# A change to a kernel

A Trainium2 kernel in Tile for eight cores. Each change is traced through the code before it is run; then its result is given, and at the end why.

## The inputs

From the reference program:

~~~python
kernel_name = 'mk_conv_preact_d2_conv_nchw512_8a238e'
~~~

The reference program's inputs, by name, type and shape, before any split over the cores:

~~~text
x: bfloat16 [8, 512, 32, 32]
L0_conv_cv1_w: bfloat16 [512, 512, 1, 1]
L0_conv_cv1_bn: bfloat16 [4, 512]
L0_conv_cv2_w: bfloat16 [512, 1024, 1, 1]
L0_conv_cv2_bn: bfloat16 [4, 512]
L0_conv_m_cv1_w: bfloat16 [2, 256, 256, 3, 3]
L0_conv_m_cv1_bn: bfloat16 [2, 4, 256]
L0_conv_m_qkv_w: bfloat16 [2, 768, 256, 1, 1]
L0_conv_m_rw: bfloat16 [2, 1, 4, 64, 1, 32]
L0_conv_m_rh: bfloat16 [2, 1, 4, 64, 32, 1]
L0_conv_m_cv2_w: bfloat16 [2, 256, 256, 1, 1]
L0_conv_m_cv2_bn: bfloat16 [2, 4, 256]
L1_conv_conv: bfloat16 [512, 512, 1, 1]
L1_conv_S: bfloat16 [512, 16]
L1_conv_T: bfloat16 [512, 16]
~~~

## The kernel

This version passes the check below. Parts that the changes do not touch are left out, as marked.

~~~python
import functools
from contextlib import ExitStack
from concourse import mybir
from concourse.libnrt import (
    PhysicalAddress,
    get_dma_mask_from_physical,
    logical_to_physical_core_id,
)
BF = mybir.dt.bfloat16
F32 = mybir.dt.float32
ALU = mybir.AluOpType
ACTF = mybir.ActivationFunctionType
# ... lines 13 to 18 stand in the diff
        "L0_conv_m_cv1_w": ("hbm", "core_a", "core_b", None, None),
        "L0_conv_m_qkv_w": ("hbm", "core_a", "core_b", None, None),
        "L0_conv_m_cv2_w": ("hbm", "core_a", "core_b", None, None),
        "L0_conv_cv2_w": (None, ("core_a", "core_b", "hbm"), None, None),
        "L1_conv_conv": (None, ("core_a", "core_b"), None, None),
        "L1_conv_S": (("core_a", "core_b"), None),
    }
@functools.cache
def _to_rank0(node_id_4):
    phys = [logical_to_physical_core_id(lg, node_id_4, trn_type="TRN2") for lg in range(128)]
    plan = {}
    for lg, ps in enumerate(phys):
        r = lg % 8
        pd = phys[lg - r]
        plan[ps] = (r, pd, get_dma_mask_from_physical(ps, pd) if r else 0)
    return tuple(plan[p] for p in range(128))
def kernel(tc, ins, outs):
    with ExitStack() as es:
        _Kernel(tc, ins, outs[0], es).run()
class _Kernel:
    def __init__(self, tc, ins, out, es):
        self.tc, self.nc, self.ins, self.out, self.es = tc, tc.nc, ins, out, es
        nc = self.nc
        self.pe, self.act, self.dve, self.pool, self.sp = nc.tensor, nc.scalar, nc.vector, nc.gpsimd, nc.sync
        self.cst = es.enter_context(tc.sbuf_pool(name="cst", bufs=1))
        self.ovp = es.enter_context(tc.sbuf_pool(name="ovp", bufs=1))
        self.ov_at = 0
        self.wrk = es.enter_context(tc.sbuf_pool(name="wrk", bufs=2))
        self.psS = es.enter_context(tc.psum_pool(name="psS", bufs=2))
        self.psA = es.enter_context(tc.psum_pool(name="psA", bufs=1))
        self.psM = es.enter_context(tc.psum_pool(name="psM", bufs=2))
    def ct(self, shape, dt, name, tag=None):
        return self.cst.tile(shape, dt, name=name, tag=tag or name)
    def ov(self, shape, dt, name):
        t = self.ovp.tile(shape, dt, name=name, offset=self.ov_at)
        n = mybir.dt.size(dt)
        for d in shape[1:]:
            n *= d
        self.ov_at += (n + 31) // 32 * 32
        return t
    def wt(self, shape, dt, name, **k):
        return self.wrk.tile(shape, dt, name=name, tag=k.pop("tag", name), **k)
    def loads(self):
        ct, ins, sp, act = self.ct, self.ins, self.sp, self.act
        self.x = [ct([128, 1024], BF, f"x{c}") for c in range(4)]
        xin = ins["x"][0].rearrange("(c p) h w -> c p (h w)", p=128)
        self.bnr = self.ov([64, 128], BF, "bnr")
        self.w1n = self.ov([128, 4, 512], BF, "w1n")
        self.mw1n = self.ov([128, 1152], BF, "mw1n")
        self.qkvn = self.ov([128, 3, 128], BF, "qkvn")
        self.mw2n = self.ov([128, 128], BF, "mw2n")
        self.w2n = self.ov([128, 4, 128], BF, "w2n")
        self.wLn = self.ov([128, 4, 128], BF, "wLn")
        self.rwt = ct([128, 2, 2, 32], BF, "rwt")
        self.rht = ct([128, 2, 2, 32], BF, "rht")
        self.stt = self.ov([128, 5, 16], BF, "stt")
        pool = self.pool
        def ld(c):
            sp.dma_start(out=self.x[c][:], in_=xin[c])
        ld(0)
        ld(3)
        ld(1)
        sp.dma_start(out=self.mw1n[:], in_=ins["L0_conv_m_cv1_w"][0].rearrange("p i a b -> p (i a b)"))
        ld(2)
        sp.dma_start(out=self.w1n[:], in_=ins["L0_conv_cv1_w"].rearrange("(t p) i a b -> p t (i a b)", p=128))
        pool.dma_start(out=self.bnr[0:16], in_=ins["L0_conv_cv1_bn"].rearrange("a (t p) -> (a t) p", p=128))
        pool.dma_start(out=self.bnr[16:32], in_=ins["L0_conv_cv2_bn"].rearrange("a (t p) -> (a t) p", p=128))
        pool.dma_start(out=self.bnr[32:48], in_=ins["L0_conv_m_cv1_bn"].rearrange("n a (t p) -> (n a t) p", p=128))
        pool.dma_start(out=self.bnr[48:64], in_=ins["L0_conv_m_cv2_bn"].rearrange("n a (t p) -> (n a t) p", p=128))
        sp.dma_start(out=self.qkvn[:], in_=ins["L0_conv_m_qkv_w"][0].rearrange("(t p) i a b -> p t (i a b)", p=128))
        sp.dma_start(out=self.mw2n[:], in_=ins["L0_conv_m_cv2_w"][0].rearrange("p i a b -> p (i a b)"))
        for n in range(2):
            sp.dma_start(out=self.rwt[:, n], in_=ins["L0_conv_m_rw"][n, 0].rearrange("h d a f -> (h d) (a f)").rearrange("(t p) f -> p t f", p=128))
            sp.dma_start(out=self.rht[:, n], in_=ins["L0_conv_m_rh"][n, 0].rearrange("h d f a -> (h d) (f a)").rearrange("(t p) f -> p t f", p=128))
        sp.dma_start(out=self.stt[:, 0], in_=ins["L1_conv_S"][:, :])
        sp.dma_start(out=self.stt[:, 1:5], in_=ins["L1_conv_T"].rearrange("(t p) g -> p t g", p=128))
        sp.dma_start(out=self.wLn[:], in_=ins["L1_conv_conv"].rearrange("(t p) i a b -> p t (i a b)", p=128))
        sp.dma_start(out=self.w2n[:], in_=ins["L0_conv_cv2_w"].rearrange("(t p) i a b -> p t (i a b)", p=128))
    def constants(self):
        ct, pool, dve = self.ct, self.pool, self.dve
        self.identf = ct([128, 128], F32, "identf")
        self.ident = ct([128, 128], BF, "ident")
        pool.memset(self.identf[:], 1.0)
        pool.affine_select(out=self.identf[:], in_=self.identf[:], pattern=[[-1, 128]], base=0,
                           channel_multiplier=1, compare_op=ALU.is_equal, fill=0.0)
        pool.tensor_copy(self.ident[:], self.identf[:])
        self.gavg = ct([128, 128], F32, "gavg")
        pool.memset(self.gavg[:], 1.0 / 16.0)
        gv = self.gavg[:].rearrange("p (g s) -> p g s", s=16)
        pool.affine_select(out=gv, in_=gv, pattern=[[-16, 8], [0, 16]], base=0, channel_multiplier=1,
                           compare_op=ALU.is_ge, fill=0.0)
        pool.affine_select(out=gv, in_=gv, pattern=[[16, 8], [0, 16]], base=15, channel_multiplier=-1,
                           compare_op=ALU.is_ge, fill=0.0)
        self.onesf = ct([128, 128], F32, "onesf")
        pool.memset(self.onesf[:], 1.0)
        self.onesb = ct([128, 128], BF, "onesb")
        pool.memset(self.onesb[:], 1.0)
        self.warm = ct([128, 512], BF, "warm")
        pool.memset(self.warm[:], 0.0)
    def constants2(self):
        ct, pool = self.ct, self.pool
        self.yp = [[ct([128, 34, 34], BF, f"yp{n}{k}") for k in range(2)] for n in range(3)]
        for n in range(3):
            for k in range(2):
                self.border(self.yp[n][k])
        self.v = ct([128, 8, 4, 65], BF, "v")
        pool.memset(self.v[:, :, :, 64:65], 1.0)
        self.iota = self.ov([128, 512], F32, "l_iota")
        pool.iota(self.iota[:], pattern=[[1, 512]], base=0, channel_multiplier=0, allow_small_or_imprecise_dtypes=True)
        self.own = ct([128, 4], F32, "l_own")
        pool.iota(self.own[:], pattern=[[128, 4]], base=0, channel_multiplier=1, allow_small_or_imprecise_dtypes=True)
    def border(self, y):
# ... lines 131 to 139 stand in the diff
            for p in range(2):
                self.pool.tensor_tensor(self.rsum[n][:, p].rearrange("q (a b) -> q a b", b=32),
                                        self.rht[:, n, p, :].unsqueeze(2).to_broadcast([128, 32, 32]),
                                        self.rwt[:, n, p, :].unsqueeze(1).to_broadcast([128, 32, 32]), op=ALU.add)
    def bn_prep(self):
        ct, pe, dve, act = self.ct, self.pe, self.dve, self.act
        bnT = self.psM.tile([128, 64], BF, name="bnT", tag="m")
        pe.transpose(bnT[:], self.bnr[:], self.ident[0:64, 0:64])
        bn = ct([128, 64], F32, "bn")
        dve.tensor_copy(bn[:], bnT[:])
        self.bns = ct([128, 16], F32, "bns")
        self.bnb = ct([128, 16], F32, "bnb")
        self.hs = ct([128, 16], F32, "hs")
        self.hb = ct([128, 16], F32, "hb")
        var = ct([128, 16], F32, "bnv")
        bns, bnb = self.bns, self.bnb
        a = bn[:, 0:32].rearrange("p (s a t) -> p s a t", s=2, a=4)
        b = bn[:, 32:64].rearrange("p (s a t) -> p s a t", s=4, a=4)
        def v4(t):
            return t[:, 0:8].rearrange("p (s t) -> p s t", s=2), t[:, 8:16].rearrange("p (s t) -> p s t", s=4)
        va, vb = v4(var)
        dve.tensor_scalar_add(va, a[:, :, 3], 0.001)
        dve.tensor_scalar_add(vb, b[:, :, 3], 0.001)
        act.activation(var[:], var[:], ACTF.Sqrt)
        if True:
            dve.reciprocal(var[:], var[:])
            for src, (vv, ss, bb) in ((a, [v4(t)[0] for t in (var, bns, bnb)]), (b, [v4(t)[1] for t in (var, bns, bnb)])):
                dve.tensor_mul(ss, src[:, :, 0], vv)
                dve.tensor_mul(bb, src[:, :, 2], ss)
                dve.tensor_sub(bb, src[:, :, 1], bb)
            dve.tensor_scalar_mul(self.hs[:], bns[:], 0.5)
            dve.tensor_scalar_mul(self.hb[:], bnb[:], 0.5)
    def gn_coef(self, mom, k, name):
        dve, wt = self.dve, self.wt
        gp = self.psM.tile([128, k, 2], F32, name=f"gp{name}", tag="m")
        self.pe.matmul(gp[:].rearrange("p a b -> p (a b)"), lhsT=self.gavg[:], rhs=mom[:].rearrange("p a b -> p (a b)"),
                       start=True, stop=True)
        g = wt([128, k, 2], F32, f"g{name}")
        dve.tensor_copy(g[:], gp[:])
        v = wt([128, k], F32, f"v{name}")
        dve.tensor_mul(v[:], g[:, :, 0], g[:, :, 0])
        dve.tensor_sub(v[:], g[:, :, 1], v[:])
        dve.tensor_scalar(v[:], v[:], 0.0, 1e-5, op0=ALU.max, op1=ALU.add)
        self.act.activation(v[:], v[:], ACTF.Sqrt)
        rstd = wt([128, k], F32, f"rs{name}")
        dve.reciprocal(rstd[:], v[:])
        nb = wt([128, k], F32, f"nb{name}")
        dve.scalar_tensor_tensor(nb[:], g[:, :, 0], -1.0, rstd[:], op0=ALU.mult, op1=ALU.mult)
        return rstd, nb
    def gn1(self):
        dve, act, wt = self.dve, self.act, self.wt
        mv = wt([128, 4, 2], F32, "mv1")
        scr = wt([128, 1024], BF, "scr1", bufs=1)
        sq = wt([128, 2], F32, "sq1")
        act.activation(scr[:], self.x[3][:], ACTF.Square, accum_out=sq[:, 1:2])
        act.activation(scr[:], self.x[3][:], ACTF.Identity, accum_out=sq[:, 0:1])
        for c in range(3):
            st = wt([128, 2, 6], F32, f"st{c}")
            for h in range(2):
                dve.bn_stats(st[:, h], self.x[c][:, h * 512:(h + 1) * 512])
            dve.bn_aggr(mv[:, c], st[:].rearrange("p a b -> p (a b)"))
        m2 = wt([128, 3], F32, "m21")
# ... lines 202 to 207 left out
        self.share(0, self.g1, self.sh1)
        self.transposes([self.w1n[:, ot, it * 128:(it + 1) * 128] for it in range(4) for ot in range(4)],
                        self.w1T[:].rearrange("p a b o -> p (a b) o"), [dve])
        rs, nb = self.gn_coef(mv, 4, "n1")
        self.warm_up(6)
        self.xn = [self.ct([128, 1024], BF, f"xn{c}") for c in range(4)]
        for c in range(4):
            if c == 3:
                act.activation(self.xn[c][:], self.x[c][:], ACTF.Identity, scale=rs[:, c:c + 1], bias=nb[:, c:c + 1])
            else:
                dve.tensor_scalar(self.xn[c][:], self.x[c][:], rs[:, c:c + 1], nb[:, c:c + 1], op0=ALU.mult, op1=ALU.add)
    def transposes(self, blocks, dst, engs):
        for n, s in enumerate(range(0, len(blocks), 8)):
            b = blocks[s:s + 8]
            pt = self.psM.tile([128, 8, 128], BF, name="pt", tag="m")
            for k, ap in enumerate(b):
                self.pe.transpose(pt[:, k], ap, self.ident[:])
            e = engs[n % len(engs)]
            (self.act.copy if e is self.act else e.tensor_copy)(dst[:, s:s + len(b)], pt[:, 0:len(b)])
    def share(self, k, dst, src):
        cc = self.cc
        inc = cc.remote_dma_broadcast_einops(dst[:], src[:], remote_sem=cc.sems[k], repeat="R p f -> S p R f")
        cc.wait_inc(cc.sems[k], inc, acquire=[dst[:]])
    def l1_prep(self):
        ct, dve, act, pe, wt = self.ct, self.dve, self.act, self.pe, self.wt
        iota, own = self.iota, self.own
        stt = self.stt
        mx = ct([128, 5], F32, "l_mx")
        dve.tensor_reduce(mx[:], stt[:], axis=AX.X, op=ALU.max)
        e = ct([128, 5, 16], F32, "l_e")
        dve.tensor_tensor(e[:], stt[:], mx[:].unsqueeze(2).to_broadcast([128, 5, 16]), op=ALU.subtract)
        act.activation(e[:], e[:], ACTF.Exp)
        yield
        sm = ct([128, 5], F32, "l_sm")
        em = ct([128, 5], F32, "l_em")
        dve.tensor_reduce(sm[:], e[:], axis=AX.X, op=ALU.add)
        dve.tensor_reduce(em[:], e[:], axis=AX.X, op=ALU.max)
        gain = ct([128, 5], F32, "l_gain")
        dve.reciprocal(gain[:], sm[:])
        dve.tensor_mul(gain[:], gain[:], em[:])
        eq = ct([128, 5, 16], F32, "l_eq")
        dve.tensor_tensor(eq[:], e[:], em[:].unsqueeze(2).to_broadcast([128, 5, 16]), op=ALU.is_equal)
        dve.scalar_tensor_tensor(eq[:], eq[:], -1024.0, iota[:, 0:16].unsqueeze(1).to_broadcast([128, 5, 16]),
                                 op0=ALU.mult, op1=ALU.add)
        idx = ct([128, 5], F32, "l_idx")
        dve.tensor_reduce(idx[:], eq[:], axis=AX.X, op=ALU.min)
        dve.tensor_scalar_add(idx[:], idx[:], 1024.0)
        def row_bcast(cols, nt, dt, idm, on, name):
            dg = wt([128, 4, 128], dt, "dg")
            for t in range(nt):
                dve.tensor_scalar_mul(dg[:, t], idm[:], cols[:, t:t + 1])
            yield
            ps = self.psM.tile([128, nt * 128], F32, name="prow", tag="m")
            for t in range(nt):
                pe.matmul(ps[:, t * 128:(t + 1) * 128], lhsT=on[:], rhs=dg[:, t], start=True, stop=True)
            r = self.ov([128, nt * 128], F32, f"l_row{name}")
            dve.tensor_copy(r[:], ps[:])
            return r
        srow = yield from row_bcast(idx[:, 0:1], 1, F32, self.identf, self.onesf, "s")
        trow = yield from row_bcast(idx[:, 1:5], 4, F32, self.identf, self.onesf, "t")
        dve.scalar_tensor_tensor(trow[:], trow[:], 512.0, iota[:], op0=ALU.mult, op1=ALU.add)
        key = ct([128, 4], F32, "l_key")
# ... lines 270 to 282 stand in the diff
        wm = self.ov([128, 4, 128], BF, "l_wm")
        pm = self.ov([128, 4, 512], BF, "l_pm")
        for t in range(4):
            dve.scalar_tensor_tensor(wm[:, t], srow[:], idx[:, 1 + t:2 + t], self.wLn[:, t], op0=ALU.is_equal, op1=ALU.mult)
            dve.tensor_scalar(pm[:, t], iota[:], rr[:, t:t + 1], gain[:, 1 + t:2 + t], op0=ALU.is_equal, op1=ALU.mult)
            yield
        ps = self.psM.tile([128, 512], F32, name="pwl", tag="m")
        for t in range(4):
            pe.matmul(ps[:], lhsT=wm[:, t], rhs=pm[:, t], start=(t == 0), stop=(t == 3))
        dve.tensor_scalar_mul(self.sh3[:, 512:1024], ps[:], gain[:, 0:1])
        self.share(2, self.g3, self.sh3)
    def mw1(self, n, it, k, mt):
        return self.g1[:, mt * 4 + it * 2 + n, k * 128:(k + 1) * 128]
    def qkv(self, n, it, ot):
        return self.g2[:, (ot // 3) * 4 + it * 2 + n, (ot % 3) * 128:(ot % 3 + 1) * 128]
    def mw2(self, n, it, mt):
        return self.g2[:, mt * 4 + it * 2 + n, 384:512]
    def w2(self, it, mt):
# ... lines 301 to 346 stand in the diff
                               start=(it == 0), stop=(it == 1))
            if wh == 0:
                self.dve.tensor_copy(self.q[:, p, sl], ps[:])
            else:
                self.dve.tensor_add(self.k[:, p, sl], ps[:], self.rsum[n][:, p, sl])
    def vv(self, n, jp):
        ps = self.psM.tile([128, 2, 4, 64], F32, name="pv", tag="m")
        for jj in range(2):
            jt = 2 * jp + jj
            for half in range(2):
                for it in range(2):
                    self.pe.matmul(ps[:, jj, 2 * half:2 * half + 2].rearrange("p a b -> p (a b)"),
# ... lines 359 to 477 stand in the diff
        self.g1 = self.ov([128, 8, 1152], BF, "g1")
        self.g2 = ct([128, 8, 512], BF, "g2")
        self.g3 = ct([128, 8, 1024], BF, "g3")
        self.sh1 = self.ov([128, 1152], BF, "sh1")
        self.sh2 = self.ov([128, 512], BF, "sh2")
        self.sh3 = self.ov([128, 1024], BF, "sh3")
        self.loads()
        with tc.collective(replica_groups=ALL, shared_outs=[self.g1[:], self.g2[:], self.g3[:]], sems=3) as cc:
            self.cc = cc
            with tc.manual_schedule(engines={ET.PE, ET.Activation, ET.DVE}):
                self.compute()
        self.gather()
# ... lines 490 to 502 stand in the diff
        self.constants2()
        for h in range(2):
            for ot in (2, 3):
                self.cv1(ot, h)
# ... lines 507 to 581 stand in the diff
                if c == 2:
                    act.activation(x1n[c][:, sl], x1[c][:, sl], ACTF.Identity, scale=rs[:, c:c + 1], bias=nb[:, c:c + 1])
                elif c == 3:
                    self.pool.tensor_scalar(x1n[c][:, sl], x1[c][:, sl], rs[:, c:c + 1], nb[:, c:c + 1], op0=ALU.mult, op1=ALU.add)
                else:
                    dve.tensor_scalar(x1n[c][:, sl], x1[c][:, sl], rs[:, c:c + 1], nb[:, c:c + 1], op0=ALU.mult, op1=ALU.add)
        self.fin = [ct([128, 1024], BF, f"fin{m}", tag=f"z{m // 2}{m % 2}") for m in range(4)]
        pl = []
        for mt in range(4):
            if mt < 2:
# ... lines 592 to 599 stand in the diff
            for h in range(2):
                sl = slice(h * 512, (h + 1) * 512)
# ... lines 602 to 622 stand in the diff
        with tc.collective(replica_groups=ALL, shared_outs=[recv[:]], sems=4) as cc:
            for arm in tc.SwitchCoreId([ET.Pool, ET.SP, ET.Activation], n=128 if same else 512):
                par = arm.node_id_4 & 1
                rank, pd, mask = _to_rank0(par)[arm.pa.phys]
                pa = PhysicalAddress.from_phys(pd)
                if rank == 0:
                    cc.wait_entry_barrier(synchronizes=[recv[:]])
                    for m in range(4):
                        sp.dma_start(out=ov[m, :, 0], in_=fin[m][:])
                    n_inc = sum(_to_rank0(par)[logical_to_physical_core_id(arm.logical % 128 + s, par, trn_type="TRN2")][2].bit_count()
                                for s in range(1, 8))
                    for m in range(4):
                        cc.wait_inc(cc.sems[m], n_inc, acquire=[recv[:, m]])
                        (sp if m % 2 else act).dma_start(out=ov[m, :, 1:8], in_=recv[:, m])
                else:
                    for m in range(4):
                        cc.remote_dma(recv[:, m, rank - 1], fin[m][:], remote_sem=cc.sems[m], pid=pa.pnc,
                                      routing_id=pa.rid, dma_engine_mask=mask)
~~~

## The check

Each version is built for the chip and then run in the instruction-level simulator with its race detector on. The run must end, and the outputs must be finite and agree with the reference within bounds. A version can fail by a data race, a semaphore race, a deadlock, NaN or inf, wrong values, a read of memory that it has not written, or a refusal by the build. The simulator fills memory that was never written with NaN and refuses most reads of bytes that still belong to an earlier tile. Tile gives a tile its slot at its first write; tiles of one tag take their slots in the order in which the code first writes them, while other ready work may be reordered; a deadlock over slots is found when the kernel is built. The race detector takes semaphore waits and drains, with what follows from them, as order. Queue order serves between TensorE's matmuls and transposes, except in the row-tile case below; on another engine it does not order a compute instruction's write after an earlier compute instruction's read, whatever the distance. It also counts as data races, when nothing orders them, two engines on one PSUM bank and 32-partition quadrant, reads included; two matmuls from different row tiles of one tiling mode into one bank and quadrant; and two Pool instructions in which different Q7 cores both read or both write the same 16 partitions, the cores being counted from each operand's start partition. A wait on an engine's compute instruction covers its earlier compute instructions. Most reads of SBUF or PSUM bytes last written under another tensor's name are refused, padding included.

## Change 1, to the kernel above

~~~diff
--- before.py
+++ after.py
@@ -13,6 +13,7 @@
 AX = mybir.AxisListType
 ET = mybir.EngineType
 ALL = [list(range(8))]
+ICR = [(0, 12), (12, 12), (24, 8)]
 def input_shard_spec():
     return {
         "x": (("core_a", "core_b", "hbm"), None, None, None),
@@ -131,9 +132,9 @@
         self.pool.memset(y[:, 0:34:33, :], 0.0)
         self.pool.memset(y[:, 1:33, 0:34:33], 0.0)
     def warm_up(self, n):
-        ps = self.psA.tile([128, 2, 512], F32, name="pwu", tag="a")
+        ps = self.psA.tile([128, 512], F32, name="pwu", tag="a0")
         for _ in range(n):
-            self.pe.matmul(ps[:, 0], lhsT=self.warm[:, 0:128], rhs=self.warm[:], start=True, stop=True)
+            self.pe.matmul(ps[:], lhsT=self.warm[:, 0:128], rhs=self.warm[:], start=True, stop=True)
     def rel_pos(self):
         self.rsum = [self.ct([128, 2, 1024], BF, f"rsum{n}") for n in range(2)]
         for n in range(2):
@@ -270,13 +271,13 @@
         dve.scalar_tensor_tensor(key[:], idx[:, 1:5], 512.0, own[:], op0=ALU.mult, op1=ALU.add)
         rk = ct([128, 4], F32, "l_rk")
         for t in range(4):
-            scr = wt([128, 512], F32, "l_scr", tag="th")
+            scr = wt([128, 512], F32, "l_scr", tag="th", bufs=3)
             dve.tensor_scalar(scr[:], trow[:], key[:, t:t + 1], 0.0, op0=ALU.is_lt, op1=ALU.add, accum_out=rk[:, t:t + 1])
             yield
         rrow = yield from row_bcast(rk, 4, F32, self.identf, self.onesf, "r")
         rr = ct([128, 4], F32, "l_rr")
         for t in range(4):
-            scr = wt([128, 512], F32, "l_scr2", tag="hh")
+            scr = wt([128, 512], F32, "l_scr2", tag="hh", bufs=3)
             dve.scalar_tensor_tensor(scr[:], iota[:], rk[:, t:t + 1], rrow[:], op0=ALU.is_equal, op1=ALU.mult,
                                      accum_out=rr[:, t:t + 1])
             yield
@@ -301,46 +302,45 @@
         return self.g3[:, it, mt * 128:(mt + 1) * 128]
     def wL(self, it, mt):
         return self.g3[:, 2 * it, 512 + mt * 128:512 + (mt + 1) * 128]
-    def th_silu(self, dst, ps, si):
-        w = ps.shape[-1]
-        th = self.wt([128, 512], F32, "th")
-        hh = self.wt([128, 512], F32, "hh")
+    def silu_steps(self, ps, w, si, done):
+        th = self.wt([128, 512], F32, "th", bufs=3)
+        hh = self.wt([128, 512], F32, "hh", bufs=3)
         self.dve.tensor_scalar(hh[:, 0:w], ps, self.hs[:, si:si + 1], self.hb[:, si:si + 1], op0=ALU.mult, op1=ALU.add)
+        yield
         self.act.activation(th[:, 0:w], hh[:, 0:w], ACTF.Tanh)
-        self.dve.scalar_tensor_tensor(dst, th[:, 0:w], 1.0, hh[:, 0:w], op0=ALU.add, op1=ALU.mult)
-    def silu(self, dst, ps, si, tanh):
-        if tanh:
-            self.th_silu(dst, ps, si)
-        else:
-            self.act.activation(dst, ps, ACTF.Silu, bias=self.bnb[:, si:si + 1], scale=self.bns[:, si:si + 1])
-    def cv1(self, ot, h, tanh=False):
+        yield
+        done(th[:, 0:w], hh[:, 0:w])
+    def silu(self, dst, ps, si):
+        self.act.activation(dst, ps, ACTF.Silu, bias=self.bnb[:, si:si + 1], scale=self.bns[:, si:si + 1])
+    def cv1(self, ot, h):
         ps = self.psM.tile([128, 512], F32, name="pc1", tag="m")
         for it in range(4):
             self.pe.matmul(ps[:], lhsT=self.w1T[:, it, ot], rhs=self.xn[it][:, h * 512:(h + 1) * 512],
                            start=(it == 0), stop=(it == 3))
         if ot >= 2:
-            self.act.activation(self.yp[0][ot - 2][:, 1 + 16 * h:17 + 16 * h, 1:33],
-                                ps[:].rearrange("p (a b) -> p a b", b=32), ACTF.Silu,
-                                bias=self.bnb[:, ot:ot + 1], scale=self.bns[:, ot:ot + 1])
+            self.silu(self.yp[0][ot - 2][:, 1 + 16 * h:17 + 16 * h, 1:33], ps[:].rearrange("p (a b) -> p a b", b=32), ot)
         else:
-            self.silu(self.t1[ot][:, h * 512:(h + 1) * 512], ps[:], ot, tanh)
+            self.silu(self.t1[ot][:, h * 512:(h + 1) * 512], ps[:], ot)
     def conv(self, n, mt, r0, nr, tanh):
         y = self.yp[n]
         box = {}
         def mm(it, k):
             if "ps" not in box:
                 box["ps"] = self.psM.tile([128, 512], F32, name="pcv", tag="m")
-            ps = box["ps"]
+            ps = box["ps"][:, 0:nr * 32]
             dy, dx = k // 3, k % 3
-            self.pe.matmul(ps[:, 0:nr * 32], lhsT=self.mw1(n, it, k, mt),
-                           rhs=y[it][:, r0 + dy:r0 + dy + nr, dx:dx + 32],
+            self.pe.matmul(ps, lhsT=self.mw1(n, it, k, mt), rhs=y[it][:, r0 + dy:r0 + dy + nr, dx:dx + 32],
                            start=(it == 0 and k == 0), stop=(it == 1 and k == 8))
             if it == 1 and k == 8:
-                self.silu(self.z[n][mt][:, r0 * 32:(r0 + nr) * 32], ps[:, 0:nr * 32], 8 + 2 * n + mt, tanh)
+                dst = self.z[n][mt][:, r0 * 32:(r0 + nr) * 32]
+                if not tanh:
+                    return self.silu(dst, ps, 8 + 2 * n + mt)
+                return self.silu_steps(ps, nr * 32, 8 + 2 * n + mt, lambda th, hh: self.dve.scalar_tensor_tensor(
+                    dst, th, 1.0, hh, op0=ALU.add, op1=ALU.mult))
         return [(nr * 32 / 1950, functools.partial(mm, it, k)) for it in range(2) for k in range(9)]
-    def qk(self, n, p, h):
+    def qk(self, n, p, h, which=(0, 1)):
         sl = slice(h * 512, (h + 1) * 512)
-        for wh in range(2):
+        for wh in which:
             ps = self.psM.tile([128, 512], F32, name="pqk", tag="m")
             for it in range(2):
                 self.pe.matmul(ps[:], lhsT=self.qkv(n, it, 2 * wh + p), rhs=self.z[n][it][:, sl],
@@ -359,119 +359,180 @@
                                    lhsT=self.z[n][it][:, jt * 128:(jt + 1) * 128], rhs=self.qkv(n, it, 4 + half),
                                    start=(it == 0), stop=(it == 1))
         self.dve.tensor_copy(self.v[:, 2 * jp:2 * jp + 2, :, 0:64], ps[:])
-    def cv2_rhs(self, it, h):
+    def cv2_rhs(self, it, c):
+        r0, nr = ICR[c]
         if it < 2:
-            return self.t1[it][:, h * 512:(h + 1) * 512]
-        return self.yp[(it - 2) // 2][it % 2][:, 1 + 16 * h:17 + 16 * h, 1:33]
-    def cv2_part(self, mt, h):
+            return self.t1[it][:, r0 * 32:(r0 + nr) * 32]
+        return self.yp[(it - 2) // 2][it % 2][:, 1 + r0:1 + r0 + nr, 1:33]
+    def cv2_mm(self, ps, mt, it, c):
+        self.pe.matmul(ps, lhsT=self.w2(it, mt), rhs=self.cv2_rhs(it, c), start=(it == 0), stop=(it == 7))
+    def cv2(self, mt, c):
         box = {}
+        w = ICR[c][1] * 32
         def mm(it):
             if it == 0:
                 box["ps"] = self.psM.tile([128, 512], F32, name="pc2", tag="m")
-            self.pe.matmul(box["ps"][:], lhsT=self.w2(it, mt), rhs=self.cv2_rhs(it, h), start=(it == 0), stop=(it == 5))
+            self.cv2_mm(box["ps"][:, 0:w], mt, it, c)
+            if it == 7:
+                return self.cv2_steps(box["ps"][:, 0:w], mt, c)
+        return [(w / 1950, functools.partial(mm, it)) for it in range(8)]
+    def cv2_part(self, mt, c):
+        box = {}
+        w = ICR[c][1] * 32
+        sl = slice(ICR[c][0] * 32, ICR[c][0] * 32 + w)
+        def mm(it):
+            if it == 0:
+                box["ps"] = self.psM.tile([128, 512], F32, name="pc2", tag="m")
+            self.pe.matmul(box["ps"][:, 0:w], lhsT=self.w2(it, mt), rhs=self.cv2_rhs(it, c), start=(it == 0), stop=(it == 5))
             if it == 5:
-                self.dve.tensor_copy(self.acc[mt][:, h * 512:(h + 1) * 512], box["ps"][:])
-        return [(0.263, functools.partial(mm, it)) for it in range(6)]
-    def cv2_fin(self, mt, h, tanh):
-        sl = slice(h * 512, (h + 1) * 512)
-        ps = self.psM.tile([128, 512], F32, name="pc3", tag="m")
-        for it in (6, 7):
-            self.pe.matmul(ps[:], lhsT=self.w2(it, mt), rhs=self.cv2_rhs(it, h), start=(it == 6), stop=(it == 7))
-        u = self.wt([128, 512], F32, "u")
-        self.dve.tensor_add(u[:], ps[:], self.acc[mt][:, sl])
-        sv = self.wt([128, 512], F32, "sv")
-        self.silu(sv[:], u[:], 4 + mt, tanh)
-        self.x1_stats(mt, h, sv)
-    def x1_stats(self, mt, h, sv, sq_dve=False):
-        sl = slice(h * 512, (h + 1) * 512)
-        x1 = self.acc[mt]
-        self.dve.scalar_tensor_tensor(x1[:, sl], sv[:], 1.0, self.x[mt][:, sl], op0=ALU.mult, op1=ALU.add,
-                                      accum_out=self.sums[:, mt, 0, h:h + 1])
+                self.dve.tensor_copy(self.x1[mt][:, sl], box["ps"][:, 0:w])
+        return [(w / 1950, functools.partial(mm, it)) for it in range(6)]
+    def cv2_fin(self, mt, c):
+        box = {}
+        w = ICR[c][1] * 32
+        sl = slice(ICR[c][0] * 32, ICR[c][0] * 32 + w)
+        def mm(it):
+            if it == 6:
+                box["ps"] = self.psM.tile([128, 512], F32, name="pc3", tag="m")
+            self.pe.matmul(box["ps"][:, 0:w], lhsT=self.w2(it, mt), rhs=self.cv2_rhs(it, c), start=(it == 6), stop=(it == 7))
+            if it == 7:
+                u = self.wt([128, 512], F32, "u")
+                self.dve.tensor_add(u[:, 0:w], box["ps"][:, 0:w], self.x1[mt][:, sl])
+                return self.cv2_steps(u[:, 0:w], mt, c)
+        return [(w / 1950, functools.partial(mm, it)) for it in (6, 7)]
+    def cv2_steps(self, ps, mt, c):
+        def done(th, hh):
+            sv = self.wt([128, 512], F32, "sv")
+            self.dve.scalar_tensor_tensor(sv[:, 0:ps.shape[-1]], th, 1.0, hh, op0=ALU.add, op1=ALU.mult)
+            self.x1_sum(mt, c, sv)
+        yield from self.silu_steps(ps, ps.shape[-1], 4 + mt, done)
+        yield
+        self.x1_sq(mt, c)
+    def x1_sum(self, mt, c, sv):
+        r0, nr = ICR[c]
+        sl = slice(r0 * 32, (r0 + nr) * 32)
+        self.dve.scalar_tensor_tensor(self.x1[mt][:, sl], sv[:, 0:nr * 32], 1.0, self.x[mt][:, sl], op0=ALU.mult,
+                                      op1=ALU.add, accum_out=self.sums[:, mt, 0, c:c + 1])
+    def x1_sq(self, mt, c, dve=False):
+        r0, nr = ICR[c]
+        x1 = self.x1[mt][:, r0 * 32:(r0 + nr) * 32]
         scr = self.wt([128, 512], BF, "sqs")
-        acc = self.sums[:, mt, 1, h:h + 1]
-        if sq_dve:
-            self.dve.scalar_tensor_tensor(scr[:], x1[:, sl], 1.0, x1[:, sl], op0=ALU.mult, op1=ALU.mult, accum_out=acc)
+        acc = self.sums[:, mt, 1, c:c + 1]
+        if dve:
+            self.dve.scalar_tensor_tensor(scr[:, 0:nr * 32], x1, 1.0, x1, op0=ALU.mult, op1=ALU.mult, accum_out=acc)
         else:
-            self.act.activation(scr[:], x1[:, sl], ACTF.Square, accum_out=acc)
-    def attention(self, n, pre, fill, plan):
+            self.act.activation(scr[:, 0:nr * 32], x1, ACTF.Square, accum_out=acc)
+    def advance(self):
+        for t in list(self.tasks):
+            if next(t, self) is self:
+                self.tasks.remove(t)
+    def spend(self, fill, us):
+        while fill and us > 0:
+            c, f = fill.pop(0)
+            g = f()
+            us -= c
+            if g is not None:
+                self.tasks.append(g)
+        return us
+    def drain(self, fill, gap=1.0):
+        while fill or self.tasks:
+            self.advance()
+            self.spend(fill, gap)
+    def attention(self, n, pre, fills):
         pe, act, dve = self.pe, self.act, self.dve
         q, k, v = self.q, self.k, self.v
-        steps = [(h, p, jt) for h in range(2) for p in range(2) for jt in range(8)]
-        ps_of, a_of = {}, {}
+        steps = [(c, p, jt) for c in range(3) for p in range(2) for jt in range(8)]
+        a_of = {}
         self.ao = {}
-        pav = {}
+        acc = {}
         def S(s):
-            h, p, jt = steps[s]
+            c, p, jt = steps[s]
+            r0, nr = ICR[c]
+            w = nr * 32
             ps = self.psS.tile([128, 2, 512], F32, name="pss", tag="s")
             for e in range(2):
-                pe.matmul(ps[:, e], lhsT=k[e * 64:(e + 1) * 64, p, jt * 128:(jt + 1) * 128],
-                          rhs=q[e * 64:(e + 1) * 64, p, h * 512:(h + 1) * 512], start=True, stop=True)
-            a = self.wt([128, 2, 512], BF, "a", bufs=4)
-            act.activation(a[:], ps[:], ACTF.Exp, scale=0.125)
+                pe.matmul(ps[:, e, 0:w], lhsT=k[e * 64:(e + 1) * 64, p, jt * 128:(jt + 1) * 128],
+                          rhs=q[e * 64:(e + 1) * 64, p, r0 * 32:r0 * 32 + w], start=True, stop=True)
+            a = self.wt([128, 2, 384], BF, "a", bufs=4)
+            act.activation(a[:, :, 0:w], ps[:, :, 0:w], ACTF.Exp, scale=0.125)
             a_of[s] = a
         def AV(s):
-            h, p, jt = steps[s]
+            c, p, jt = steps[s]
+            nb = ICR[c][1] // 4
             if jt == 0:
-                pav[0] = self.psA.tile([128, 2, 512], F32, name="pav", tag="a")
+                acc[0] = [self.psA.tile([128, 512], F32, name="pav", tag=f"a{l}") for l in range(2)]
             a = a_of.pop(s)
-            for ib in range(4):
+            for ib in range(nb):
                 for e in range(2):
-                    c0 = ((ib % 2) * 2 + e) * 65
-                    pe.matmul(pav[0][:, ib // 2, c0:c0 + 65], lhsT=a[:, e, ib * 128:(ib + 1) * 128],
-                              rhs=v[:, jt, 2 * p + e, :], start=(jt == 0 and ib % 2 == 0 and e == 0), stop=(jt == 7),
-                              skip_group_check=True)
+                    c0 = (ib * 2 + e) * 65
+                    for l in range(2):
+                        pe.matmul(acc[0][l][:, c0:c0 + 65], lhsT=a[l * 64:(l + 1) * 64, e, ib * 128:(ib + 1) * 128],
+                                  rhs=v[l * 64:(l + 1) * 64, jt, 2 * p + e, :], start=(jt == 0 and c0 == 0), stop=(jt == 7),
+                                  skip_group_check=True)
             if jt == 7:
+                w = nb * 130
                 if p == 0:
-                    self.ao[h] = self.wt([128, 4, 256], BF, "ao")
-                for bk in range(2):
-                    pv4 = pav[0][:, bk, 0:260].rearrange("p (a b) -> p a b", b=65)
-                    rc = self.wt([128, 4, 1], F32, "rc")
-                    dve.reciprocal(rc[:], pv4[:, :, 64:65])
-                    dve.tensor_mul(self.ao[h][:, 2 * bk:2 * bk + 2, p * 128:(p + 1) * 128].rearrange("p a (e d) -> p a e d", d=64),
-                                   pv4[:, :, 0:64].rearrange("p (a e) d -> p a e d", e=2),
-                                   rc[:].rearrange("p (a e) o -> p a e o", e=2).to_broadcast([128, 2, 2, 64]))
-        debt = 0.0
+                    self.ao[c] = self.wt([128, 3, 256], BF, "ao")
+                sm = self.wt([128, 390], F32, "av1")
+                dve.tensor_copy(sm[:, 0:w], acc[0][0][:, 0:w])
+                dve.tensor_add(sm[:, 0:w], sm[:, 0:w], acc[0][1][:, 0:w])
+                s3 = sm[:, 0:w].rearrange("p (a b) -> p a b", b=65)
+                rc = self.wt([128, 6, 1], F32, "rc")
+                dve.reciprocal(rc[:, 0:2 * nb], s3[:, :, 64:65])
+                dve.tensor_mul(self.ao[c][:, 0:nb, p * 128:(p + 1) * 128].rearrange("p a (e d) -> p a e d", d=64),
+                               s3[:, :, 0:64].rearrange("p (a e) d -> p a e d", e=2),
+                               rc[:, 0:2 * nb].rearrange("p (a e) o -> p a e o", e=2).to_broadcast([128, nb, 2, 64]))
         N = len(steps)
-        for f in pre.get(0, []):
-            f()
+        def ahead(s):
+            for f in pre.get(s, []):
+                g = f()
+                if g is not None:
+                    self.tasks.append(g)
+        ahead(0)
         S(0)
         for s in range(N):
-            for f in pre.get(s + 1, []):
-                f()
+            ahead(s + 1)
             if s + 1 < N:
                 S(s + 1)
             if s >= 1:
                 AV(s - 1)
-            debt += plan
-            while debt > 0 and fill:
-                c, f = fill.pop(0)
-                f()
-                debt -= c
+            self.advance()
+            for a, b, fill in fills:
+                if a <= s <= b and ((s - a) % 2 == 1 or s == b):
+                    self.spend(fill, 1e9 if s == b else sum(c for c, _ in fill) * 2 / (b - s + 2))
         AV(N - 1)
-    def epi_T(self, h):
+    def epi(self, n, c):
+        r0, nr = ICR[c]
+        w, nb = nr * 32, nr // 4
+        aoT = self.wt([128, 2, 384], BF, "aoT")
         for p in range(2):
-            self.epi_T1(h, p)
-    def epi_T1(self, h, p):
-        if p == 0:
-            self.aoT = self.wt([128, 2, 512], BF, "aoT")
-        if True:
-            pt = self.psM.tile([128, 512], BF, name="pat", tag="m")
-            for ib in range(4):
-                self.pe.transpose(pt[:, ib * 128:(ib + 1) * 128], self.ao[h][:, ib, p * 128:(p + 1) * 128], self.ident[:])
-            self.dve.tensor_copy(self.aoT[:, p], pt[:])
-    def epi_M(self, n, h):
+            pt = self.psM.tile([128, 384], BF, name="pat", tag="m")
+            for ib in range(nb):
+                self.pe.transpose(pt[:, ib * 128:(ib + 1) * 128], self.ao[c][:, ib, p * 128:(p + 1) * 128], self.ident[:])
+            self.dve.tensor_copy(aoT[:, p, 0:w], pt[:, 0:w])
+            yield
+        pend = []
+        def finish(mt):
+            def done(th, hh):
+                zs = self.wt([128, 384], BF, "zs")
+                self.dve.scalar_tensor_tensor(zs[:, 0:w], th, 1.0, hh, op0=ALU.add, op1=ALU.mult)
+                self.dve.tensor_add(self.yp[n + 1][mt][:, 1 + r0:1 + r0 + nr, 1:33], self.yp[n][mt][:, 1 + r0:1 + r0 + nr, 1:33],
+                                    zs[:, 0:w].rearrange("p (a b) -> p a b", b=32))
+            return done
         for mt in range(2):
-            self.epi_M1(n, h, mt)
-    def epi_M1(self, n, h, mt):
-        if True:
             ps = self.psM.tile([128, 512], F32, name="pm2", tag="m")
             for p in range(2):
-                self.pe.matmul(ps[:], lhsT=self.mw2(n, p, mt), rhs=self.aoT[:, p], start=(p == 0), stop=(p == 1))
-            zs = self.wt([128, 512], BF, "zs")
-            self.th_silu(zs[:], ps[:], 12 + 2 * n + mt)
-            self.dve.tensor_add(self.yp[n + 1][mt][:, 1 + 16 * h:17 + 16 * h, 1:33],
-                                self.yp[n][mt][:, 1 + 16 * h:17 + 16 * h, 1:33],
-                                zs[:].rearrange("p (a b) -> p a b", b=32))
+                self.pe.matmul(ps[:, 0:w], lhsT=self.mw2(n, p, mt), rhs=aoT[:, p, 0:w], start=(p == 0), stop=(p == 1))
+            pend.append(self.silu_steps(ps[:, 0:w], w, 12 + 2 * n + mt, finish(mt)))
+            yield
+            for g in list(pend):
+                if next(g, self) is self:
+                    pend.remove(g)
+        while pend:
+            yield
+            for g in list(pend):
+                if next(g, self) is self:
+                    pend.remove(g)
     def run(self):
         tc = self.tc
         ct = self.ct
@@ -490,13 +551,14 @@
     def compute(self):
         ct, pe, act, dve = self.ct, self.pe, self.act, self.dve
         P = functools.partial
+        self.tasks = []
         self.w1T = self.ov([128, 4, 4, 128], BF, "w1T")
         self.t1 = [ct([128, 1024], BF, f"t1{k}") for k in range(2)]
         self.z = [[ct([128, 1024], BF, f"z{n}{k}") for k in range(2)] for n in range(2)]
         self.q = self.ov([128, 2, 1024], BF, "q")
         self.k = self.ov([128, 2, 1024], BF, "k")
-        self.acc = [ct([128, 1024], F32, f"acc{m}") for m in range(4)]
-        self.sums = ct([128, 4, 2, 2], F32, "sums")
+        self.x1 = [ct([128, 1024], F32, f"x1{m}") for m in range(4)]
+        self.sums = ct([128, 4, 2, 3], F32, "sums")
         self.constants()
         self.gn1()
         self.bn_prep()
@@ -507,75 +569,51 @@
         self.transposes([self.qkvn[:, t] for t in range(3)] + [self.mw2n[:]],
                         self.sh2[:].rearrange("p (k o) -> p k o", o=128), [dve])
         self.share(1, self.g2, self.sh2)
-        for h in range(2):
-            for ot in (0, 1):
-                self.cv1(ot, h)
         self.rel_pos()
         self.transposes([self.w2n[:, t] for t in range(4)], self.sh3[:, 0:512].rearrange("p (k o) -> p k o", o=128), [dve])
-        side = self.l1_prep()
-        cnt = 0
-        for r in ((0, 16), (16, 16)):
-            for mt in range(2):
-                for _, f in self.conv(0, mt, *r, tanh=False):
-                    f()
-                    cnt += 1
-                    if cnt % 3 == 0:
-                        next(side, None)
-        for _ in side:
-            pass
+        for mt in range(2):
+            for _, f in self.conv(0, mt, 0, 16, tanh=False):
+                f()
         def pre_of(n):
-            return {0: [P(self.qk, n, 0, 0), P(self.vv, n, 0)], 2: [P(self.qk, n, 0, 1)], 3: [P(self.vv, n, 1)],
-                    5: [P(self.vv, n, 2)], 6: [P(self.qk, n, 1, 0)], 7: [P(self.vv, n, 3)], 9: [P(self.qk, n, 1, 1)],
-                    19: [P(self.epi_T1, 0, 0)], 20: [P(self.epi_T1, 0, 1)], 22: [P(self.epi_M1, n, 0, 0)],
-                    24: [P(self.epi_M1, n, 0, 1)]}
-        R0, R1, R2 = (0, 15), (15, 9), (24, 8)
-        self.attention(0, pre_of(0), [], 0)
-        c00 = self.conv(1, 0, *R0, tanh=False)
-        c01 = self.conv(1, 1, *R0, tanh=False)
-        for _, f in c00[:6]:
-            f()
-        self.epi_T(1)
-        for _, f in c00[6:12]:
-            f()
-        self.epi_M(0, 1)
-        for _, f in c00[12:] + c01:
-            f()
-        for r in (R1, R2):
-            for mt in range(2):
-                for _, f in self.conv(1, mt, *r, tanh=False):
-                    f()
-        fill = []
-        for mt in range(4):
-            fill += self.cv2_part(mt, 0)
+            return {0: [P(self.qk, n, 0, 0), P(self.vv, n, 0)], 3: [P(self.vv, n, 1)],
+                    4: [self.advance, P(self.qk, n, 1, 0), self.advance, self.advance, self.advance, P(self.qk, n, 0, 1)],
+                    5: [P(self.vv, n, 2)], 7: [P(self.vv, n, 3)], 10: [P(self.qk, n, 1, 1)],
+                    19: [P(self.epi, n, 0)], 35: [P(self.epi, n, 1)]}
+        def conv(n, r0, nr):
+            return self.conv(n, 0, r0, nr, True) + self.conv(n, 1, r0, nr, True)
+        pre = pre_of(0)
+        pre[6] = [self.l1_prep]
+        c20, c21 = conv(1, 0, 11), conv(1, 11, 12)
+        self.attention(0, pre, [(0, 2, conv(0, 16, 16)), (8, 26, self.cv1_fill()), (28, 42, c20), (44, 47, c21[:10])])
+        c21 = c21[10:]
+        self.finish_attention(0, c21)
+        self.drain(c21)
         pre = pre_of(1)
-        for mt in range(4):
-            pre[26 + mt] = [P(self.cv2_fin, mt, 0, True)]
-        self.attention(1, pre, fill, 0.25)
-        self.rest_fill(fill, 1000)
+        self.attention(1, pre, [(0, 2, conv(1, 23, 9)), (8, 26, [u for mt in range(4) for u in self.cv2_part(mt, 1)]),
+                                (28, 42, [u for mt in range(4) for u in self.cv2(mt, 0)]),
+                                (44, 47, [u for mt in range(4) for u in self.cv2_fin(mt, 1)])])
         late, pss = [], []
+        w = ICR[2][1] * 32
         for mt in range(4):
             if mt % 2 == 0:
                 t = self.psS.tile([128, 2, 512], F32, name="pc4", tag="s")
-            pss.append(t[:, mt % 2])
-            late += [(0.263, P(self.cv2_mm, pss[mt], mt, it)) for it in range(6)]
-        self.rest_fill(late, 1.3)
-        self.epi_T(1)
-        self.rest_fill(late, 1.0)
-        self.epi_M(1, 1)
-        self.rest_fill(late, 1000)
+            pss.append(t[:, mt % 2, 0:w])
+            late += [(w / 1950, P(self.cv2_mm, pss[mt], mt, it, 2)) for it in range(6)]
+        self.finish_attention(1, late)
         for mt in range(4):
             for it in (6, 7):
-                self.cv2_mm(pss[mt], mt, it)
+                self.cv2_mm(pss[mt], mt, it, 2)
             sv = self.wt([128, 512], F32, "sv")
-            self.silu(sv[:], pss[mt], 4 + mt, False)
-            self.x1_stats(mt, 1, sv, sq_dve=(mt >= 2))
+            self.silu(sv[:, 0:w], pss[mt], 4 + mt)
+            self.x1_sum(mt, 2, sv)
+            self.x1_sq(mt, 2, dve=(mt >= 2))
         mom = ct([128, 4, 2], F32, "mom2")
-        dve.tensor_tensor(mom[:], self.sums[:, :, :, 0], self.sums[:, :, :, 1], op=ALU.add)
+        dve.tensor_reduce(mom[:], self.sums[:], axis=AX.X, op=ALU.add)
         dve.tensor_scalar_mul(mom[:], mom[:], 1.0 / 1024.0)
         self.warm_up(8)
         rs, nb = self.gn_coef(mom, 4, "n2")
         x1n = [ct([128, 1024], BF, f"x1n{c}", tag=f"xn{c}") for c in range(4)]
-        x1 = self.acc
+        x1 = self.x1
         for h in range(2):
             sl = slice(h * 512, (h + 1) * 512)
             for c in range(4):
@@ -592,8 +630,7 @@
                 t = self.psS.tile([128, 2, 512], F32, name="pl", tag="s")
                 pl.append([t[:, 0], t[:, 1]])
             elif mt == 2:
-                t = self.psA.tile([128, 2, 512], F32, name="pl", tag="a")
-                pl.append([t[:, 0], t[:, 1]])
+                pl.append([self.psA.tile([128, 512], F32, name="pl", tag=f"a{l}")[:] for l in range(2)])
             else:
                 pl.append([self.psM.tile([128, 512], F32, name="pl", tag="m")[:] for _ in range(2)])
         for mt in range(4):
@@ -602,21 +639,27 @@
                 for it in range(4):
                     pe.matmul(pl[mt][h], lhsT=self.wL(it, mt), rhs=x1n[it][:, sl], start=(it == 0), stop=(it == 3))
                 dve.tensor_add(self.fin[mt][:, sl], pl[mt][h], x1[mt][:, sl])
-    def cv2_mm(self, ps, mt, it):
-        self.pe.matmul(ps, lhsT=self.w2(it, mt), rhs=self.cv2_rhs(it, 1), start=(it == 0), stop=(it == 7))
-    def rest_fill(self, fill, us):
-        while fill and us > 0:
-            c, f = fill.pop(0)
-            f()
-            us -= c
-    def rest_fill(self, fill, us):
-        while fill and us > 0:
-            c, f = fill.pop(0)
-            f()
-            us -= c
+    def finish_attention(self, n, fill):
+        self.spend(fill, 1.5)
+        self.tasks.append(self.epi(n, 2))
+        self.drain(fill, 0.6)
+    def cv1_fill(self):
+        out = []
+        for ot in range(2):
+            for h in range(2):
+                box = {}
+                def mm(it, ot=ot, h=h, box=box):
+                    sl = slice(h * 512, (h + 1) * 512)
+                    if it == 0:
+                        box["ps"] = self.psM.tile([128, 512], F32, name="pc1", tag="m")
+                    self.pe.matmul(box["ps"][:], lhsT=self.w1T[:, it, ot], rhs=self.xn[it][:, sl], start=(it == 0), stop=(it == 3))
+                    if it == 3:
+                        return self.silu_steps(box["ps"][:], 512, ot, lambda th, hh: self.dve.scalar_tensor_tensor(
+                            self.t1[ot][:, sl], th, 1.0, hh, op0=ALU.add, op1=ALU.mult))
+                out += [(0.263, functools.partial(mm, it)) for it in range(4)]
+        return out
     def gather(self):
         tc, sp, act, fin = self.tc, self.sp, self.act, self.fin
-        print("ov bytes", self.ov_at)
         recv = self.ovp.tile([128, 4, 7, 1024], BF, name="recv", offset=0)
         ov = self.out.rearrange("b (m p) h w -> m p b (h w)", p=128)
         same = _to_rank0(0) == _to_rank0(1)
~~~

### Trace

1. Hunks in order.
   - `ICR = [(0, 12), (12, 12), (24, 8)]`: three row chunks, 384, 384 and 256 columns.
   - `warm_up`: tile becomes `[128, 512]`, tag `a0`.
   - `l_scr`, `l_scr2`: tags `th`, `hh`, now `bufs=3`.
   - `silu_steps` replaces `th_silu` and is a generator; `cv1` loses its tanh branch; `conv` returns a generator if `tanh`; `qk` gains `which`.
   - `cv2`, `cv2_part`, `cv2_fin`, `x1_sum`, `x1_sq`: by chunk; `acc` becomes `x1`.
   - `advance`, `spend`, `drain`: a task list.
   - `attention`: 48 steps, AV split over two 64-row halves into tags `a0`, `a1`; `epi` is a generator.
   - `compute`: `sums` is `[128, 4, 2, 3]`, new `pre_of`, fill windows, `l1_prep` as a task.
   - Tail: `pl` for `mt == 2` from `a0`, `a1`; `finish_attention`, `cv1_fill`; the print goes.

2. PSUM total: `psS` 2 slots of two banks = 4; `psA` `a0` and `a1` = 2; `psM` tag `m`, `bufs=2` = 2. Eight banks, which is all there are.

3. Does the AV split put two row tiles into one bank? For half `l`, the output is `acc[0][l][:, c0:c0 + 65]`, and each `l` has its own tile under `a{l}`, hence its own bank. The Trainium skill's PSUM page says that tensor writes of different row tiles into one bank and quadrant collide; here the banks differ. Last columns for nb=3: c0 = 5*65 = 325, end 390, under 512.

4. Accumulation flags: `start=(jt == 0 and c0 == 0)` fires once per bank per (c, p), clearing the bank's bits; later columns of jt=0 find clear bits and overwrite, and jt 1..7 add. Correct per the same page's zero-region account. The evacuation uses a `tensor_copy` and then a `tensor_add` with one PSUM input, which is legal for the vector engine.

5. Shapes: `rc[:, 0:2 * nb]` is [128, 6, 1] against `s3[:, :, 64:65]` [128, 6, 1] for nb=3, and 4 for nb=2. `sums` reduced over the last axis gives [128, 4, 2], matching `mom`. These agree.

6. Does the generator form change when PSUM slots are freed? In `silu_steps` the first statement that reads `ps` is `self.dve.tensor_scalar(hh[:, 0:w], ps, ...)`. Calling it runs nothing; that DVE read is issued only at the first `next`, in `advance`. So after the last matmul of a conv the tile stays unread until the next `advance`. With only two `m` slots, the number of unread tiles has to be followed by hand.

7. Attention 0, first window: `(0, 2, conv(0, 16, 16))`. The list has 36 units, each 512/1950 = 0.2626, total 9.45.
   - `ahead(0)`: `qk(0,0,0)` uses two `m` tiles and `vv(0,0)` one; each is copied by DVE at once. Nothing pending. `S(0)`.
   - s=0: `ahead(1)` has no key; `S(1)`; `advance` on an empty list. Window: (0-0)%2 = 0 and s != 2, so no spending.
   - s=1: `ahead(2)` empty; `S(2)`; `AV(0)`; `advance` empty. Window: (1-0)%2 = 1, budget 9.45*2/(2-1+2) = 6.30, that is 24 units. Units 0..17 fill tile A (mt=0); unit 17 returns a generator G0, which `spend` appends to `tasks` and does not start. Units 18..23 open tile B (mt=1) and put six matmuls into it.
   At the end of s=1, A is complete but unread, and B is partly accumulated. Both `m` slots are held.

8. What comes next at s=2? The loop body begins with `ahead(s + 1)`, that is `pre[3] = [P(self.vv, n, 1)]`. `vv` creates `pv`, tag `m`: tile C. Its matmuls are issued on PE here, followed at once by `self.dve.tensor_copy(self.v[:, 2 * jp:2 * jp + 2, :, 0:64], ps[:])`. Only after that, after `S(3)` and `AV(1)`, does `self.advance()` start G0 and issue A's read on DVE.

9. Can a slot come free for C?
   - B needs its remaining 12 matmuls, which stand on PE after C's.
   - A needs the `hh` read, which stands on DVE after C's copy.
   - C's copy waits for C's matmuls, and those wait for a slot.
   So PE waits for A's read, DVE sits at C's copy in front of that read, and that copy waits for PE. This is a cycle.

10. Could the scheduler move A's read forward? It is ready work by its data. The code is run inside `tc.manual_schedule(engines={ET.PE, ET.Activation, ET.DVE})`, which names both engines in the cycle, so their order is taken as the written one. The exact implementation of that call is not printed; its name and engine list are the basis. Tiles of one tag also take slots in written order, A, B, C, so C cannot use a slot earlier.

11. Could rounding change the budget enough? 24 units against 24 units: float error may make it 25, never below 19. B is opened at unit 18 in every case, so A is pending and B is open.

12. Does another hook call `advance` before `vv(0,1)`? `pre[4]` has `self.advance` first and three more before its last `qk`, which guards later steps, but `pre[3]` is a bare `vv`. Nothing closes the cycle there. Attention 1 has `conv(1, 23, 9)`, the same 36-unit window, and meets the same pattern at its `pre[3]`.

13. Remaining places.
   - `t1` is written by the `cv1_fill` generators during steps 8 to 26 of attention 0 and read by `cv2` only in attention 1, so the order holds.
   - In `cv1_fill`, `ot`, `h` and `box` are default arguments, so there is no late binding.
   - `z` columns for `vv(0,1)` are 256:512, written by the direct conv of rows 0..16.
   - SBUF: `th` and `hh` add 4 KiB, `av1` about 3 KiB, `a`, `ao`, `aoT`, `zs` shrink by about 4.5 KiB; the growth is small and the total is not formed.

14. Weighing: no collision, flag or shape fault was found in the AV split. The first fault met is the slot cycle on tag `m` at step s=2 of attention 0, which does not depend on timing. It should be found as a deadlock when the kernel is built. The one reservation is whether manual scheduling fixes the DVE order, which its use strongly suggests. The forecast is a deadlock.

Verdict before the run: it deadlocks (chance of passing: 11 in 100).

### Result

The version deadlocked.

~~~text
concourse.bass_interp.DeadlockException: Deadlock detected!
Tile pv_478 (needed by I-479, InstMatmult from kernel.py::358) is waiting for a slot of tag 'm' of pool 'psM' (bufs=2); all of that tag's slots are held by pcv_451, pcv_470.
If the tiles on a line above must be live at the same time, raise bufs= for their tag or give some of them another tag.
Core 0, ins I-480, InstMatmult from kernel.py::358 deadlocked waiting for instruction I-479, InstMatmult from kernel.py::358 to start in instruction I-480
Core 0, ins I-481, InstMatmult from kernel.py::358 deadlocked waiting for instruction I-480, InstMatmult from kernel.py::358 to start in instruction I-481
Core 0, ins I-485, InstMatmult from kernel.py::358 deadlocked waiting for instruction I-484, InstMatmult from kernels/tile_own_3
~~~

## Trying a fix

Steps 7 to 9 found it: pv_478 is tile C, pcv_451 is A, unread, and pcv_470 is B, open; the last line is cut. Starting returned generators in `spend` supplies A's read before C, and likewise before `pm2` at step 36; `pre[3]` alone would miss that.

~~~diff
--- before.py
+++ after.py
@@ -433,4 +433,5 @@
             us -= c
             if g is not None:
+                next(g)
                 self.tasks.append(g)
         return us
~~~

Every finished fill tile is now read on DVE before another `m` tile is written. By count, at most one open fill tile and one unread `pm2` remain, also at step 36 of both attentions. `hh` is held earlier: three at once in the first `drain`, exactly `bufs=3`. A generator still has its later steps for `advance`. Left are faults that the deadlock hid, so passing is likely but not sure. Chance of passing: 80 in 100.

The patched version passed the check.

The run confirms the cause and that three `hh` slots suffice. The patch cures the fault for the check; nothing was run on a chip. It gives up only the pause between a fill tile's last matmul and its first read. `epi` still leaves `pm2` unread over a `yield`: by count it fits, but a `next` there would be safer. What the try says of step 36 shows a full tag, not a deadlock. Without the patch `pm2` would indeed be asked for there while one fill tile is unread and one is open. But the read of the unread tile follows in the same `advance`, and no DVE instruction between the two waits for `pm2`. By the written order of each engine DVE can therefore reach that read and free the slot. This was counted from the code, not run.

## Why change 1 failed

The deciding rule is that calling a generator issues nothing: the DVE read that frees a PSUM tile enters the written order only at the first `next`. Under `manual_schedule` each named engine keeps its written order. With both slots held, a third tile therefore deadlocks when the reading engine has, in front of the read that would free a slot, an instruction that waits for the third tile. Here that instruction is the `tensor_copy` of `vv`, and the open tile B cannot help, since its remaining matmuls stand behind C's on PE. The rule comes from the slot message together with `silu_steps`, `spend` and `vv`.

Before the change, `th_silu` and the direct `silu` issued the PSUM read inside the call, so no finished `m` tile stayed unread.

On a chip. The build stops while the instructions are being ordered, so no program exists and nothing reaches a chip.

The trace in hindsight. The forecast was right, and steps 6 to 9 decided it.

Step 7 says "Units 18..23 open tile B" and "six matmuls"; likely seven. The message's tile numbers leave 471 to 477 for matmuls between B and C, so 25 units were spent. Step 9's "remaining 12 matmuls" is then 11. Step 11 had allowed 25.

Step 13's "read by `cv2` only in attention 1" is incomplete: `cv2_part` and the late `cv2_mm` also read `t1`, all after it is written. Its "steps 8 to 26" is only the fill window: by the code the last unit falls at step 25, and its generator writes `t1` at step 28 in the failing version and at step 27 in the patched version, still before attention 1.

Step 10 rested on the name of `manual_schedule`; the result bears out its ordering. Step 12's second instance in attention 1 was not run in the failing form; the patched version covers it and passed.

To carry over. When an epilogue becomes a generator under a manual schedule, find where its first `next` falls and count the finished but unread PSUM tiles and the open ones against `bufs` at each later tile request of the same tag. Where they fill it, check whether an instruction in front of the late read, on the reading engine, waits for the new tile; if so, move the read before it.
